# A change to a kernel

A Trainium2 kernel in raw Bass. Each change is traced through the code before it is run; then its result is given, and at the end why.

## The inputs

From the reference program:

~~~python
kernel_name = 'mk_xattn_ffn_d4_seqx_r8_a664a6'
~~~

The reference program's inputs, by name, type and shape:

~~~text
x: float32 [8, 128, 128]
ctx_1024: float32 [8, 128, 128]
mask_Bx1xSxS2_bk0: bool [8, 1, 128, 128]
L0_xattn_Wq: float32 [128, 128]
L0_xattn_Wk: float32 [128, 128]
L0_xattn_Wv: float32 [128, 128]
L0_xattn_Wo: float32 [128, 128]
L0_ffn_Ws: float32 [128, 8]
L0_ffn_bs: float32 [8]
L0_ffn_W1: float32 [8, 128, 512]
L0_ffn_b1: float32 [8, 512]
L0_ffn_W2: float32 [8, 512, 128]
L0_ffn_b2: float32 [8, 128]
L1_xattn_W_q: float32 [128, 128]
L1_xattn_W_k: float32 [128, 128]
L1_xattn_W_v: float32 [128, 128]
L1_xattn_W_proj: float32 [128, 128]
L1_xattn_b_proj: float32 [128]
L1_ffn_w_gate: float32 [384, 128]
L1_ffn_w_up: float32 [384, 128]
L1_ffn_w_down: float32 [128, 384]
L2_xattn_Wq: float32 [128, 128]
L2_xattn_bq: float32 [128]
L2_xattn_Wkv: float32 [128, 256]
L2_xattn_bkv: float32 [256]
L2_xattn_Wo: float32 [128, 128]
L2_xattn_bo: float32 [128]
L2_ffn_centroids: float32 [8, 128]
L2_ffn_ln_g: float32 [8, 128]
L2_ffn_ln_b: float32 [8, 128]
L2_ffn_W1: float32 [8, 128, 512]
L2_ffn_b1: float32 [8, 512]
L2_ffn_W2: float32 [8, 512, 128]
L2_ffn_b2: float32 [8, 128]
L3_xattn_Wq: float32 [16, 128, 8]
L3_xattn_bq: float32 [16, 8]
L3_xattn_Wk: float32 [16, 128, 8]
L3_xattn_bk: float32 [16, 8]
L3_xattn_Wv: float32 [16, 128, 8]
L3_xattn_bv: float32 [16, 8]
L3_xattn_Wo: float32 [128, 128]
L3_xattn_bo: float32 [128]
L3_ffn_routers: float32 [4, 128, 16]
L3_ffn_W1: float32 [16, 128, 512]
L3_ffn_W2: float32 [16, 512, 128]
~~~

## The kernel

This version passes the check below. Parts that the changes do not touch are left out, as marked.

~~~python
import concourse.bass as bass
from concourse import mybir
from contextlib import ExitStack
F32 = mybir.dt.float32
BF16 = mybir.dt.bfloat16
I32 = mybir.dt.int32
U32 = mybir.dt.uint32
U8 = mybir.dt.uint8
ALU = mybir.AluOpType
ACT = mybir.ActivationFunctionType
AX = mybir.AxisListType
P = 128
B = 8
D = 128
# ... lines 15 to 18 left out
KB = 4
PHASES = 2 * 8 + 3
F = 512
# ... lines 22 to 24 left out
E8, E16 = 8, 16
SB = 32
NS = P // SB
XG = 8
# ... lines 29 to 31 left out
NG = GS + GD
# ... lines 33 to 36 left out
RW = 2 * P + 4
PAD_ID = B * P
OLD = [B, NG, NG, NG]
FIRST = NG - 3
NT = 4
BITS = [26, 22, 18, 14, 10, 6, 2, 0]
# ... lines 43 to 65 left out
        self.layer, self.kind, self.E, self.nb = layer, kind, E, nb
        self.before, self.par = before, par
# ... lines 68 to 76 left out
def build(nc, a, out):
    ctx = ExitStack()
    with ctx:
# ... lines 80 to 82 left out
        def S(name):
            if name not in sems:
                sems[name] = ctx.enter_context(nc.semaphore(name))
            return sems[name]
# ... lines 87 to 89 left out
        xn = sb("xn", [P, B, D])
# ... lines 91 to 149 left out
        b2p = sb("b2p", [E8, D])
# ... lines 151 to 161 left out
        erev = sb("erev", [P, E16])
        c1 = sb("c1", [P, E16])
        blocks = sb("blocks", [P, E16 + 1])
        before = sb("before", [P, E16 + 1])
# ... lines 166 to 187 left out
        tok = sb("tok", [P, NG], I32)
# ... lines 189 to 193 left out
        hs = sb("hs", [P, F])
        hT = sb("hT", [P, F])
# ... lines 196 to 210 left out
        ohT = scr[0:E8, 1024:1024 + B * P]
# ... lines 212 to 228 left out
        rows = scr[:, 0:NG * RW].rearrange("p (g c) -> p g c", g=NG)
# ... lines 230 to 237 left out
        padded = sb("padded", [P, NG])
# ... lines 239 to 249 left out
        erevn = wqTf[:, NG * E16:2 * NG * E16].rearrange("p (b e) -> p b e", b=NG)
# ... lines 251 to 259 left out
        psum = ctx.enter_context(nc.psum_tensor("psum", [P, 8, 512], F32))
        bank = [psum[:, n, :] for n in range(8)]
# ... lines 262 to 280 left out
        def pool_attention(pool, L, tiles):
            n0 = B * L
            for i in tiles:
                if i == KB and L in OB:
                    pool.wait_ge(S("ld_bo"), 16 * 5)
                    pool.tensor_tensor(x[:, :, :], x[:, :, :], bo[:, OB[L], :].unsqueeze(1).to_broadcast([P, B, D]), ALU.add
                                       ).then_inc(S("x_biased"), 1)
                for c in range(2):
                    pool.wait_ge(S("k_copied"), 4 * L + 2 * (i // 4) + c + 1)
                    if i >= KB:
                        pool.wait_ge(S(f"weights_ps{c}"), n0 + i - KB + 1)
                    pool.tensor_tensor(Km[:, i % KB, c, :, :], KT[:, c, i, :].unsqueeze(1).to_broadcast([P, 2, P]),
                                       hmask2[:, :].unsqueeze(2).to_broadcast([P, 2, P]), ALU.mult
                                       ).then_inc(S(f"km_ready{c}"), 1)
# ... lines 295 to 298 left out
        def act_attention(act, L):
            n0 = B * L
            def copies(dst, src_sem, done, row, which):
                for n in which:
                    h, c = n // 2, n % 2
                    act.wait_ge(S(src_sem), 4 * L + n + 1)
                    act.activation(dst[:, c, 4 * h:4 * h + 4, :].rearrange("p b k -> p (b k)"), bank[4 + n],
                                   ACT.Identity, bias=bcol[:, row, c:c + 1]).then_inc(S(done), 1)
# ... lines 307 to 336 left out
        def tile_stats(dve, tiles, src):
            for b in tiles:
                last = dve.bn_stats(stats[:, b, :], src[:, b, :])
            return last
        def part_variance(dve, link, n, i, last):
            link(dve, last)
            for b in PARTS[n][i]:
                last = dve.bn_aggr(mv[:, b, :], stats[:, b, :])
            last.then_inc(S("var_ready"), 1)
# ... lines 346 to 356 left out
        def dve_values(dve, L):
            if L > 0:
                dve.wait_ge(S("ld_bo"), 16 * 5)
            for n in range(2):
# ... lines 361 to 363 left out
                if L in VB:
                    for b in range(4):
                        last = dve.tensor_tensor(dst[:, b], src[:, b],
                                                 bv[:, VB[L], :].rearrange("p (h d) -> p h d", h=H), ALU.add)
                else:
                    last = dve.tensor_copy(dst, src)
            last.then_inc(S("v_copied"), 1)
        def dve_attention(dve, link, L):
# ... lines 372 to 419 left out
            for i in range(B + 2):
# ... lines 421 to 431 left out
                if i >= B:
                    dve.wait_ge(S("x_res"), n0 + i - 2)
                    last = tile_stats(dve, [i - 3], x)
# ... lines 435 to 447 left out
                if 2 < i < B:
                    dve.wait_ge(S("x_res"), n0 + i - 2)
                    last = tile_stats(dve, [i - 3], x)
# ... lines 451 to 460 left out
            normalise_tiles(dve, n, 1, x, xn, PARTS[n][1])
        def unread(pe, b, n):
            for _ in range(n):
                pe.matmul(bank[b], identb[:, :], spareb, start=True, stop=True)
# ... lines 465 to 467 left out
        def pe_xnT(pe, m, ready, n):
            for b in range(B):
                if b == ENDED[0].stop:
                    unread(pe, 5, 5)
                pe.wait_ge(S(ready), n + b + 1)
                ins = pe.transpose(bank[b // 4][:, P * (b % 4):P * (b % 4) + P], xn[:, b, :], ident[:, :])
                if b % 4 == 3:
                    ins.then_inc(S("xnT_ps"), 1)
        def pe_attention(pe, L):
# ... lines 477 to 484 left out
            if L == 3:
                pe.wait_ge(S("y_ready"), M0.nb + M1.nb)
                pe.wait_ge(S("hT_copied"), M0.nb + M1.nb)
# ... lines 488 to 491 left out
            def phase(p, n):
# ... lines 493 to 508 left out
                if scoring:
                    for s in (n, n + 2):
                        rows = slice(32 * s, 32 * s + 32)
                        ins = pe.matmul(bank[2 * c + s // 2][:, 2 * P * n:2 * P * n + 2 * P], QT[rows, c, i, :],
                                        Km[rows, i % KB, c, :, :].rearrange("p v k -> p (v k)"),
# ... lines 514 to 516 left out
                if weighing:
                    for v in range(2):
                        for s in (1 - n, 3 - n):
                            rows = slice(32 * s, 32 * s + 32)
                            k = P * (2 * (1 - n) + v)
                            ins = pe.matmul(bank[WU + s // 2][:, k:k + P], Km[rows, j % KB, d, v, :], Qa[rows, d, :],
# ... lines 523 to 568 left out
            def turn_outputs(i):
# ... lines 570 to 572 left out
                elif i + 2 == B:
# ... lines 574 to 584 left out
            def turn(n):
                for b in HALVES[n]:
                    pe.wait_ge(S("xn_ready"), XR[L] + b + 1)
                    ins = pe.transpose(bank[6 * n][:, P * (b % 4):P * (b % 4) + P], xn[:, b, :], ident[:, :])
# ... lines 589 to 597 left out
                                wv[:, L, :], start=True, stop=True)
                if b % 4 == 3:
                    ins.then_inc(S("v_ps"), 1)
            if L == 1:
# ... lines 602 to 607 stand in the diff
            pe.wait_ge(S("k_copied"), 4 * L + 3)
            turn(1)
            pe.wait_ge(S("q_copied"), 4 * L + 1)
            phase(0, 0)
# ... lines 612 to 624 left out
            turn_maxima(0)
            phase(2, 1)
            for i in range(B):
                ahead = i + 1 < B
# ... lines 629 to 634 stand in the diff
                if i > 0:
                    attend(i - 1, 1)
                if i > 1:
                    out_project(i - 2)
                if i == 0 and L > 0:
                    unread(pe, 6, 4)
# ... lines 641 to 645 left out
                phase(2 * i + 4, 1)
                attend(i, 0)
                if ahead and L == 0:
                    turn_maxima(i + 1)
# ... lines 650 to 655 stand in the diff
            out_transpose(B - 2)
            if L == 0:
                pe.wait_ge(S("fill_ready"), 2)
            unread(pe, 0, 2)
            turn_outputs(B - 1)
            out_project(B - 2)
            unread(pe, 0, 4)
            out_transpose(B - 1)
            unread(pe, 0, 2)
            out_project(B - 1)
            unread(pe, 0, 3)
        def steps(nb, first, last, step):
            for j in range(first, last):
                step(j, j % 2, lambda d, j=j: 0 <= j + d < nb)
        def expert(eng, m, j):
            return j
        def pe_blocks(pe, m, pick):
            n0 = m.before
            w1, w2 = W1[m.layer], W2[m.layer]
            def tokens(j, p):
# ... lines 676 to 678 left out
                pe.transpose(bank[0][:, 0:P], xs[:, p, :], ident[:, :]).then_inc(S("xsT_ps"), 1)
            def hidden(j, p):
                e = expert(pe, m, j)
                pe.wait_ge(S("xsT_copied"), n0 + j + 1)
                pe.matmul(bank[1], xsT[:, p, :], w1[:, bass.ds(e * F, F)], start=True, stop=True
                          ).then_inc(S("h_ps"), 1)
            def transposes(j):
# ... lines 686 to 688 left out
                for c in range(FC):
                    ins = pe.transpose(bank[2][:, P * c:P * c + P], hs[:, P * c:P * c + P], ident[:, :])
                ins.then_inc(S("hT_ps"), 1)
            def combine(j, p):
                pe.wait_ge(S("y_ready"), n0 + j + 1)
# ... lines 694 to 697 left out
            def outputs(j, p):
                e = expert(pe, m, j)
                pe.wait_ge(S("hT_copied"), n0 + j + 1)
                if due(n0 + j):
                    pe.wait_ge(S("y_ready"), n0 + j)
                for c in range(FC):
                    ins = pe.matmul(bank[3][:, 0:D], hT[:, P * c:P * c + P], w2[:, bass.ds(e * F + P * c, D)],
# ... lines 705 to 719 left out
            steps(m.nb, -1, m.nb + 2, step)
        def act_blocks(act, m):
            n0 = m.before
            def hidden(j, p):
# ... lines 724 to 726 left out
                act.activation(hs[:, :], hb[:, :], ACT.Gelu_apprx_tanh).then_inc(S("h_ready"), 1)
# ... lines 728 to 730 left out
            steps(m.nb, -1, m.nb + 1, step)
        def dve_blocks(dve, link, m, hots, chosen):
            n0 = m.before
            def copy_hT(j):
# ... lines 735 to 737 left out
                dve.tensor_copy(hT[:, :], bank[2]).then_inc(S("hT_copied"), 1)
            def copy_xsT(j, p):
                dve.wait_ge(S("xsT_ps"), n0 + j + 1)
# ... lines 741 to 743 left out
            def hidden(j):
                e = expert(dve, m, j)
                dve.wait_ge(S("h_ps"), n0 + j + 1)
                bias = b1r[:, bass.ds(e, 1), :].rearrange("p a f -> p (a f)")
                if due(n0 + j):
                    dve.wait_ge(S("h_ready"), n0 + j)
                dve.tensor_tensor(hb[:, :], bank[1], bias, ALU.add).then_inc(S("hb_ready"), 1)
            def outputs(j, p):
                e = expert(dve, m, j)
                bias = b2r[:, e, :]
# ... lines 754 to 757 left out
                dve.tensor_scalar(oh[:, p, :], tokf, idxf[:, bass.ds(j, 1)], rv[:, bass.ds(j, 1)],
                                  ALU.is_equal, ALU.mult)
                dve.tensor_tensor(ys[:, p, :], bank[3][:, 0:D], bias, ALU.add).then_inc(S("y_ready"), 1)
# ... lines 761 to 773 left out
            steps(m.nb, -1, m.nb + 1, step)
# ... lines 775 to 797 left out
        def dve_softmax(dve, link, k, E, bias=None):
            v = lambda t: t[:, 0:B * E].rearrange("p (b e) -> p b e", b=B)
            dve.wait_ge(S("logits"), k.logits + 1)
            if bias is None:
                link(dve, dve.tensor_copy(lg[:, 0:B * E], bank[4][:, 0:B * E]))
            else:
                link(dve, dve.tensor_tensor(v(lg), v(bank[4]), bias.unsqueeze(1).to_broadcast([P, B, E]), ALU.add))
# ... lines 805 to 815 left out
        def pe_choice(pe):
            pe_xnT(pe, 1, "xn_ready", B)
            unread(pe, 5, 3)
# ... lines 819 to 829 left out
            ins.then_inc(S("late_ps"), 1)
            pe.wait_ge(S("tokens_numbered"), 2)
            pe.wait_ge(S("late_copied"), 5)
            for r in range(len(BITS)):
# ... lines 834 to 839 stand in the diff
            pe.wait_ge(S("late_copied"), 6)
            pe.wait_ge(S("pick_step"), 2)
            pe_prefix(pe, E16).then_inc(S("pick_ps"), 1)
            pe.wait_ge(S("tokens_numbered"), 3)
# ... lines 844 to 851 left out
            for e in range(3):
                pick(e)
                if e > 0:
                    unread(pe, 3, 4 * e)
            pe.wait_ge(S("sums_clear"), 1)
            pe_blocks(pe, M0, pick)
        def dve_choice(dve, link):
            dve_softmax(dve, link, M0, E8, bs8[:, :]).then_inc(S("probs"), 1)
            for r, bit in enumerate(BITS):
                dve.tensor_scalar(kv[:, r:r + 1], iotp[:, :], ROWS - 1 if r + 1 < len(BITS) else 3, bit,
                                  ALU.bitwise_and, ALU.logical_shift_left)
            link(dve, dve.memset(lowf[:, 0:1], 0.0))
            for r in range(WHOLE):
                last = dve.tensor_scalar(kvm[:, r:r + 1], kv[:, r + 1:r + 2], -2.0 ** BITS[r], None, ALU.add)
            link(dve, last)
            rows = psum[:, 6:8, :].rearrange("p a n -> p (a n)")
            digit = lambda r: bank[4 + r % 2][:, 400 + r:401 + r]
            dve.wait_ge(S("probsT"), 1)
            def test(r, limit):
                link(dve, dve.tensor_scalar(above, rows, limit.bitcast(F32), None, ALU.is_ge, ALU.add,
                                            accum_out=cnt[:, :]))
                dve.tensor_scalar(enough[:, :], cnt[:, :], CAP - 0.5, 0.25 if r + 1 == len(BITS) else 2.0 ** BITS[r],
                                  ALU.is_ge, ALU.mult).then_inc(S("enough"), 1)
            limit = kv[:, 0:1]
            for r in range(WHOLE):
                test(r, limit)
                if r > 0:
                    link(dve, dve.scalar_tensor_tensor(lowf[:, 0:1], digit(r - 1), -2.0 ** BITS[r - 1], lowf[:, 0:1], ALU.add, ALU.add))
# ... lines 880 to 885 left out
            link(dve, dve.scalar_tensor_tensor(lowf[:, 0:1], digit(r - 1), -2.0 ** BITS[r - 1], lowf[:, 0:1], ALU.add, ALU.add))
            link(dve, dve.tensor_scalar(lowf[:, 1:2], lowf[:, 0:1], -2.0 ** BITS[r], None, ALU.add))
# ... lines 888 to 890 left out
            for r in range(WHOLE + 1, len(BITS)):
                test(r, cand)
                if r + 1 < len(BITS):
                    link(dve, dve.tensor_tensor(base, low, kv[:, r + 1:r + 2], ALU.bitwise_or))
                dve.wait_ge(S("digit_ps"), r + 1)
                link(dve, dve.tensor_scalar(delta, digit(r), -2.0 ** BITS[r], None, ALU.add))
                if r + 1 < len(BITS):
# ... lines 898 to 902 left out
            over = ohb[:, 0:B * E16].rearrange("p (b g e) -> p b g e", b=B, g=2)
# ... lines 904 to 933 left out
            dve.wait_ge(S("combined"), M0.nb)
            def add(n):
                xv = x[:, 4 * n:4 * n + 4, :].rearrange("p b d -> p (b d)")
                dve.tensor_tensor(xv, xv, bank[6 + n], ALU.add).then_inc(S("x_combined"), 1)
                dve.wait_ge(S("x_combined"), n + 1)
            sum_and_normalise(dve, link, XL[1], add)
        def pool_choice(pool, link):
            def gather(j):
                p = j % 2
                if due(j - 1):
                    pool.wait_ge(S("xsT_ps"), j - 1)
                pool.indirect_dma_start(xs[:, p, :], None, xn_d[:, :], bass.IndirectOffsetOnAxis(idx[:, j:j + 1], 0)
# ... lines 946 to 966 left out
        def dve_quantised_weights(dve, link):
            v = wqr[:, :, :].rearrange("p n (k i) -> p (n k) i", i=32)
            wide = lambda t: t[:, :].unsqueeze(2).to_broadcast([P, 36, 32])
            flat = wqr[:, :, :].rearrange("p n k -> p (n k)")
# ... lines 971 to 975 left out
            link(dve, dve.tensor_scalar(flat, flat, WMAX, -WMAX - 1.0, ALU.min, ALU.max))
            link(dve, dve.tensor_scalar(flat, flat, MAGIC, MAGIC, ALU.add, ALU.subtract))
# ... lines 978 to 993 left out
        def act_later_weights(act):
            act.wait_ge(S("late_ps"), 1)
            for n, dst in enumerate((wq[:, 1, :, 0:DH], wk[:, 1, :, 0:DH])):
# ... lines 997 to 1006 left out
        def act_keep(act):
            act.wait_ge(S("late_ps"), 6)
            act.activation(keepT[:, :, :], psum[:, 2:4, :].rearrange("p a (b q) -> p (a b) q", b=4), ACT.Copy, scale=-1.0 / FILL, bias=1.0).then_inc(S("late_copied"), 1)
        def scale_of(k):
            return qs[:, k, :] if k < 3 else qo[:, k - 3, :]
        def dve_scale(dve, link, k, unit=None):
# ... lines 1013 to 1030 left out
        def dve_quantised(dve, link):
# ... lines 1032 to 1043 left out
            def row_max_products(which):
                for n in range(6):
                    dve.wait_ge(S("gu_ps"), 6 * which + n + 1)
                    c, k, h = GU[n] if which == 0 else GU[n // 2 + 3 * (n % 2)]
                    last = dve.tensor_reduce(rs[:, n:n + 1], bank[k], AX.X, ALU.max, apply_absolute_value=True)
# ... lines 1049 to 1058 left out
            for c in range(QC):
# ... lines 1060 to 1062 left out
                last = dve.tensor_reduce(rs[:, c:c + 1], v, AX.X, ALU.max, apply_absolute_value=True)
# ... lines 1064 to 1067 left out
            for c in range(QC):
# ... lines 1069 to 1076 left out
                last = dve.tensor_reduce(rs[:, c:c + 1], v, AX.X, ALU.max, apply_absolute_value=True)
# ... lines 1078 to 1084 left out
            def add(n):
                dve.wait_ge(S("down_ps"), n + 1)
                xv = x[:, 4 * n:4 * n + 4, :].rearrange("p b d -> p (b d)")
                dve.scalar_tensor_tensor(xv, bank[n], qw[:, 0:1], xv, ALU.mult, ALU.add).then_inc(S("x_quantised"), 1)
                dve.wait_ge(S("x_quantised"), n + 1)
            sum_and_normalise(dve, link, XL[2], add)
        def act_quantised(act):
# ... lines 1092 to 1099 left out
            for c in range(1, QC):
                act.activation(QG[:, c, :].rearrange("p (h n) -> p h n", h=2), psum[:, PAIRS[c], :], ACT.Identity,
                               scale=qg[:, 1:2], bias=magic).then_inc(S("gate2_taken"), 1)
            for c in range(QC):
# ... lines 1104 to 1112 left out
                act.activation(QV[:, c, :], QV[:, c, :], ACT.Relu, bias=unmagic).then_inc(S("gate_scaled"), 1)
            act.wait_ge(S("q_scale"), 3)
            for c in range(QC):
                act.activation(QU[:, c, :].rearrange("p (h n) -> p h n", h=2), psum[:, PAIRS[c], :], ACT.Identity,
                               scale=scale_of(2)[:, 1:2], bias=magic).then_inc(S("up_taken"), 1)
# ... lines 1118 to 1132 left out
            act.activation(QV[:, 2, :], QV[:, 2, :], ACT.Identity, bias=unmagic).then_inc(S("act_scaled"), 1)
            act.wait_ge(S("b2_folded_ps"), 1)
            act.activation(b2p[:, :], bank[6][0:E8, P:P + D], ACT.Copy).then_inc(S("b2_folded"), 1)
        def pool_quantised(pool):
            pool.memset(hT[:, :], 0.0).then_inc(S("b1z_clear"), 1)
            pool.memset(hs[:, :], 0.0).then_inc(S("b1z_clear"), 1)
# ... lines 1139 to 1147 left out
        def pe_quantised(pe):
# ... lines 1149 to 1201 left out
            unread(pe, 5, 4)
            turn_b1()
            unread(pe, 5, 4)
            fold_b2(range(E8 - 2))
            unread(pe, 5, 3)
            pe_scale(pe, 4)
            fold_b2(range(E8 - 2, E8))
            for c, n in ((0, 0), (0, 1), (1, 0), (2, 0), (1, 1), (2, 1)):
                if c == 0:
                    pe.wait_ge(S("o_whole"), n + 1)
                elif c == 1:
# ... lines 1213 to 1215 left out
                for b in HALVES[n]:
# ... lines 1217 to 1221 left out
        LAY = [M1] + MC
# ... lines 1223 to 1225 left out
        def chain_group(li, g):
            return LAY[li + 1].before + g
# ... lines 1228 to 1233 left out
        def rows_in(li, g):
            n = g // XG + 1
            if li >= 0:
                n += (NG - g % XG + XG - 1) // XG * li + (NG8 - g % XG + XG - 1) // XG
            return 16 * n
# ... lines 1239 to 1253 left out
        def sp_combined(sp):
            sp.wait_ge(S("rows_out"), 16 * NG8)
# ... lines 1256 to 1259 left out
        def sp_rows(sp, li):
            for g in range(NG):
                sp.wait_ge(S("y_ready"), chain_group(li, g) + 1)
                sp.dma_start(rows_to[li][P * g:P * g + P, :], rows[:, g, :]).then_inc(S("rows_stored"), 16)
        def act_stage(act, li, d):
# ... lines 1265 to 1267 left out
            if d >= len(W2d):
                act.wait_ge(S("y_ps"), chain_group(li, at(li, (d - len(W2d)) // 2)) + 1)
            for u, e in enumerate(staged_experts(mybir.EngineType.Activation, li, d)):
                ins = act.activation(W2d[d % len(W2d)][:, F * u:F * u + F], W2[k.layer][:, bass.ds(e * F, F)], ACT.Copy)
            ins.then_inc(S("w2_staged"), 1)
        def act_steps(act, li, hidden, outputs):
            nb = LAY[li + 1].nb
# ... lines 1275 to 1277 left out
            for t in range(nb + 2):
                if t < nb:
# ... lines 1280 to 1285 left out
        def act_routed(act):
            act_xnT(act, M1.xt)
            for n in range(2):
                act.wait_ge(S("ohT_ps"), n + 1)
                act.activation(ohT[:, 512 * n:512 * n + 512], bank[6 + n][0:E8, :], ACT.Copy).then_inc(S("ohT_copied"), 1)
            for n, dst in enumerate((hs, hT)):
                act.wait_ge(S("bias_ps"), n + 1)
                act.activation(dst[:, :], bank[6 + n], ACT.Copy).then_inc(S("bias_copied"), 1)
            act.wait_ge(S("ld_e2"), 16 * (1 + FC))
            def hidden(g):
                n = chain_group(-1, g)
# ... lines 1297 to 1300 left out
            def outputs(g):
                act.wait_ge(S("y_ps"), chain_group(-1, g) + 1)
                act.activation(ysg[:, g, :], bank[[5, 7][g % 2]][:, 0:D], ACT.Copy).then_inc(S("y_ready"), 1)
            act_steps(act, -1, hidden, outputs)
        def act_layer(act, li):
# ... lines 1306 to 1310 left out
            act.activation(lt[:, 0:nt * E16], lg[:, 0:nt * E16], ACT.Exp).then_inc(S("logits_exp"), 1)
# ... lines 1312 to 1314 left out
            def hidden(g):
                n = chain_group(li, g)
# ... lines 1317 to 1320 left out
            def outputs(g):
                act.wait_ge(S("y_ps"), chain_group(li, g) + 1)
                if g == 0:
                    act.wait_ge(S("wslot_ready"), li + 1)
                act.activation(rows[:, g, 0:D], bank[[5, 7][g % 2]][:, 0:D], ACT.Copy,
                               scale=wslot[:, ORDER[g]:ORDER[g] + 1]).then_inc(S("y_ready"), 1)
            act_steps(act, li, hidden, outputs if li < NT - 1 else None)
        def pool_routed(pool):
# ... lines 1329 to 1335 left out
            def gather(g):
                q = ORDER8[g]
                if g >= XG:
                    pool.wait_ge(S("xsT_ps"), chain_group(-1, g - XG) + 1)
                pool.indirect_dma_start(xsg[:, g % XG, :], None, xn_d[0:B * P + P, :],
                                        bass.IndirectOffsetOnAxis(rowi[:, q:q + 1], 0)
                                        ).then_inc(S(f"rows_in{g % XG}"), 16)
            def scatter(g):
                q = ORDER8[g]
                pool.wait_ge(S("y_ready"), chain_group(-1, g) + 1)
                pool.indirect_dma_start(yb_d[:, :], bass.IndirectOffsetOnAxis(tok[:, q:q + 1], 0),
# ... lines 1347 to 1364 stand in the diff
            pool.wait_ge(S("group1_ready"), k.route + 1)
            pool.tensor_tensor(fromg[:, 0:nt, 0, :], groupn[:, 0:nt, :],
                               offs[:, min(li, 1), 0:nt].unsqueeze(2).to_broadcast([P, nt, NG]), ALU.mult
                               ).then_inc(S("tokg_ready"), 1)
            pool.wait_ge(S("rowi_ready"), k.route + 1)
            if li == 0:
                pool.wait_ge(S("xn_stored"), 64)
            else:
# ... lines 1373 to 1405 stand in the diff
            sf, gr = slotf[:, 0:nt], group[:, 0:nt]
            rows_more = blocks[:, 1:E + 1]
            link(dve, dve.tensor_scalar(rows_more, totals, float(SB), (SB + 1) / 2, ALU.max, ALU.subtract))
# ... lines 1409 to 1411 left out
            link(dve, dve.scalar_tensor_tensor(v(lg), v(rank), OWN + SB, over(c1), ALU.is_ge, ALU.mult))
# ... lines 1413 to 1425 left out
        def dve_stage(dve, li, d):
# ... lines 1427 to 1429 left out
            if d >= len(W1d):
                dve.wait_ge(S("h_ps"), chain_group(li, at(li, (d - len(W1d)) // 2)) + 1)
            if li == 0 and d == 2:
                dve.wait_ge(S("xn_stored"), 64)
            for u, e in enumerate(staged_experts(mybir.EngineType.DVE, li, d)):
                if li < 0:
                    dve.tensor_copy(nbd[:, d // 2, :, 2 * (d % 2) + u:2 * (d % 2) + u + 1], nb1[:, :, bass.ds(e, 1)])
                ins = dve.tensor_copy((W1d if li < 0 else W1x)[d % len(W1d)][:, F * u:F * u + F], W1[k.layer][:, bass.ds(e * F, F)])
# ... lines 1438 to 1440 left out
        def dve_routed(dve, link):
# ... lines 1442 to 1445 left out
            normalise_tiles(dve, 6, 0, xn, xn2, range(B))
# ... lines 1447 to 1450 left out
            link(dve, dve.tensor_tensor(v(lg), v(lg), erev[:, 0:E].unsqueeze(1).to_broadcast([P, B, E]), ALU.mult))
# ... lines 1452 to 1465 left out
            dve.tensor_copy(tok[:, :], bank[4][:, 256:256 + NG]).then_inc(S("tok_ready"), 1)
# ... lines 1467 to 1470 left out
            def copy_xsT(g):
                n = chain_group(-1, g)
                dve.wait_ge(S("xsT_ps"), n + 1)
# ... lines 1474 to 1481 left out
            def copy_hT(g):
                n = chain_group(-1, g)
# ... lines 1484 to 1494 left out
            for t in range(k.nb + 1):
                if t > 0:
                    copy_hT(t - 1)
                if t + 1 < k.nb:
                    copy_xsT(t + 1)
# ... lines 1500 to 1506 stand in the diff
                h = slice(4 * n, 4 * n + 4)
                link(dve, dve.tensor_tensor(x[:, h, :], x[:, h, :], yt[:, h, :], ALU.add))
            sum_and_normalise(dve, link, XL[3], add)
        def dve_choose(dve, link, li, part, tiles):
            E, n, b0 = E16, len(tiles), tiles[0]
# ... lines 1512 to 1518 left out
            if li == 0:
                reversed_ids = erev[:, :].unsqueeze(1).to_broadcast([P, n, E])
            else:
                dve.wait_ge(S("pads_marked"), li)
                reversed_ids = erevn[:, b0:b0 + n, :]
            link(dve, dve.scalar_tensor_tensor(cut(ranked), cut(lg), TIE, reversed_ids, ALU.is_ge, ALU.mult))
            link(dve, dve.tensor_reduce(best.unsqueeze(2), cut(ranked), AX.X, ALU.max))
            return dve.scalar_tensor_tensor(cut(ohb), wide, E16 + 0.5, cut(ranked), ALU.min, ALU.is_equal)
        def dve_layer(dve, link, li):
            k = LAY[li + 1]
            nt = OLD[li]
            E = E16
# ... lines 1531 to 1535 left out
            def copy_xsT(g):
                n = chain_group(li, g)
                dve.wait_ge(S("xsT_ps"), n + 1)
# ... lines 1539 to 1541 left out
            def copy_hT(g):
                n = chain_group(li, g)
# ... lines 1544 to 1547 left out
            def sum_output(g):
                dve.wait_ge(S("y_ps"), chain_group(li, g) + 1)
                dve.scalar_tensor_tensor(rows[:, g, 0:D], bank[[5, 7][g % 2]][:, 0:D], wslot[:, ORDER[g]:ORDER[g] + 1],
                                         rows[:, g, D:2 * D], ALU.mult, ALU.add).then_inc(S("y_ready"), 1)
            if li == 0:
                last = dve_choose(dve, link, li, 0, range(B))
            else:
# ... lines 1555 to 1557 left out
                last = dve_choose(dve, link, li, 1, range(FIRST, NG))
            last.then_inc(S("onehot"), 1)
# ... lines 1560 to 1573 left out
            with nc.allow_low_precision(reason="the sum of two whole numbers, written as a row's number"):
# ... lines 1575 to 1589 left out
            for t in range(k.nb + 1):
                if t > 0:
                    copy_hT(t - 1)
                if t + 1 < k.nb:
# ... lines 1594 to 1599 left out
                if t > 2:
                    if li < NT - 1:
# ... lines 1602 to 1607 left out
            if li == NT - 1:
                for g in range(NG - 2, NG):
                    sum_output(g)
        def pe_hidden(pe, li, g):
            n = chain_group(li, g)
# ... lines 1613 to 1622 left out
        def pe_turn_hidden(pe, li, g):
            n = chain_group(li, g)
# ... lines 1625 to 1630 left out
        def pe_outputs(pe, li, g):
            n = chain_group(li, g)
# ... lines 1633 to 1635 left out
            if g > 1:
                pe.wait_ge(S("y_ready"), n - 1)
                if 0 <= li < NT - 1:
# ... lines 1639 to 1646 left out
        def pe_tokens(pe, li, g, buffer):
            pe.wait_ge(S(f"rows_in{g % XG}"), rows_in(li, g))
            pe.wait_ge(S("xsT_copied"), chain_group(li, g))
            pe.transpose(bank[0][:, 0:P], buffer, ident[:, :]).then_inc(S("xsT_ps"), 1)
        def pe_routed(pe):
            k = M1
            for n in range(2):
                for b in range(4 * n, 4 * n + 4):
                    if b == ENDED[0].stop:
                        unread(pe, 5, 9)
                    pe.wait_ge(S("xn_ready"), 5 * B + b + 1)
                    ins = pe.transpose(bank[n][:, P * (b % 4):P * (b % 4) + P], xn[:, b, :], ident[:, :])
# ... lines 1659 to 1665 stand in the diff
                                identb[:, :], start=True, stop=True)
# ... lines 1667 to 1678 stand in the diff
                pe.matmul(bank[4][:, 256:256 + NG], identb[:, :], blank[:, n, :], start=n == 0, stop=False)
            for b in range(B):
                for n in range(2):
# ... lines 1682 to 1688 stand in the diff
                if t < k.nb:
                    pe_hidden(pe, -1, t)
                if 0 < t <= k.nb:
                    pe_turn_hidden(pe, -1, t - 1)
                if t + 1 < k.nb:
                    pe_tokens(pe, -1, t + 1, xsg[:, (t + 1) % XG, :])
                if t > 1:
                    pe_outputs(pe, -1, t - 2)
        def pe_layer(pe, li):
            k = LAY[li + 1]
            nt = OLD[li]
            E = E16
            def turn_rows(g):
                n = chain_group(li, g)
                pe.wait_ge(S("y_ready"), n + 1)
                pe.transpose(bank[[5, 7][g % 2]][:, P:2 * P], rows[:, g, 0:D], ident[:, :]).then_inc(S("yT_ps"), 1)
# ... lines 1705 to 1712 left out
            if li == 0:
                for n in range(2):
                    for b in range(4 * n, 4 * n + 4):
                        pe.wait_ge(S("xn_ready"), 8 * B + b + 1)
                        ins = pe.transpose(bank[n][:, P * (b % 4):P * (b % 4) + P], xn[:, b, :], ident[:, :])
                    ins.then_inc(S("xnT_ps"), 1)
                pe.wait_ge(S("ld_rw16"), 16)
                unread(pe, 5, 3)
                pe_logits(pe, k, rw16[:, 0, :], E)
                unread(pe, 6, 10)
            else:
                unread(pe, 6, 6)
# ... lines 1725 to 1733 left out
            unread(pe, 6, 18)
            pe.wait_ge(S("tokg_ready"), k.route + 1)
            numbers = bank[4][:, 256:256 + 2 * NG]
            pe.matmul(numbers, identb[:, :], zrow[:, min(li, 1), :], start=True, stop=False)
            for b in range(nt):
                if b % (nt // 2) == 0:
                    pe.wait_ge(S("lane1_ready"), lanes_due(li, b))
                ins = pe.matmul(numbers, lanen[:, :, b], fromg[:, b, :, :].rearrange("p n g -> p (n g)"),
                                start=False, stop=b == nt - 1)
            ins.then_inc(S("tok_ps"), 1)
            unread(pe, 6, 14)
# ... lines 1745 to 1752 left out
            more = li < NT - 1
            pe_tokens(pe, li, 0, rows[:, 0, 0:D])
            for t in range(NG + 1):
# ... lines 1756 to 1759 left out
                if t + 1 < NG:
                    pe_tokens(pe, li, t + 1, rows[:, t + 1, 0:D])
# ... lines 1762 to 1787 left out
        def _(sp):
# ... lines 1789 to 1799 left out
            for n, k in enumerate(["w_gate", "w_up"]):
# ... lines 1801 to 1808 left out
            for n, k in enumerate(["W_q", "W_k", "W_v", "W_proj"]):
                sp.dma_start(wraw[:, 6 + n, :], a["L1_xattn_" + k]).then_inc(S("ld_wt"), 16)
            for n, k in enumerate(["ln_g", "ln_b", "centroids"]):
# ... lines 1812 to 1823 left out
            for n, k in enumerate(["L1_xattn_b_proj", "L2_xattn_bo", "L3_xattn_bo"]):
# ... lines 1825 to 1837 left out
            sp.dma_start(xn_d[B * P:B * P + P, :], hT[:, 0:D]).then_inc(S("spare_cleared"), 16)
# ... lines 1839 to 1841 left out
            with nc.allow_non_contiguous_dma(reason="the numbers beside each row"):
                sp.dma_start(xr_d[0:B * P, 2 * D:RW].rearrange("(b p) c -> p b c", p=P), ids[:, :, :]).then_inc(S("spare_cleared"), 16)
            sp.wait_ge(S("xn_ready"), 2 * B)
            sp.dma_start(xn_d[0:B * P, :].rearrange("(b p) d -> p b d", p=P), xn[:, :, :]).then_inc(S("xn_stored"), 16)
# ... lines 1846 to 1848 left out
            sp.wait_ge(S("y_ready"), M0.nb)
            sp.dma_start(W1[3].rearrange("p (e f) -> p e f", e=E16), a["L3_ffn_W1"].rearrange("e d f -> d e f")
# ... lines 1851 to 1854 left out
            for c in range(FC):
                sp.dma_start(W2[3].rearrange("p (e c d) -> p e c d", e=E16, c=FC)[:, :, c, :],
                             a["L3_ffn_W2"][:, P * c:P * c + P, :].rearrange("e p d -> p e d")).then_inc(S("ld_e3"), 16)
            sp.wait_ge(S("xn_ready"), 9 * B)
            for n, t in enumerate((xn, x)):
                sp.dma_start(xr_d[0:B * P, D * n:D * n + D].rearrange("(b p) d -> p b d", p=P), t[:, :, :]
                             ).then_inc(S("xn_stored"), 16)
            for li in range(NT - 1):
                sp_rows(sp, li)
            sp.wait_ge(S("rows_out"), 16 * (NG8 + NG))
        @block.gpsimd
        def _(pool):
# ... lines 1867 to 1888 left out
            link(pool, pool.affine_select(out=hmask[:, :], in_=hmask[:, :], compare_op=ALU.is_ge, fill=0.0, base=0,
                                          pattern=[[-ROWS, HC]], channel_multiplier=1))
            link(pool, pool.affine_select(out=hmask[:, :], in_=hmask[:, :], compare_op=ALU.is_ge, fill=0.0,
# ... lines 1892 to 1898 left out
            pool.memset(hT[:, :], 0.0).then_inc(S("zero"), 1)
# ... lines 1900 to 1902 left out
                                          pattern=[[1, P]], channel_multiplier=-1))
            pool.tensor_scalar(erev[:, :], iot[:, 0:E16], -1.0, float(E16), ALU.mult, ALU.add)
            pool.tensor_copy(lanes[:, :], iot[:, :])
# ... lines 1906 to 1911 stand in the diff
            pool.memset(blocks[:, 0:1], 0.0)
            pool.tensor_scalar(own[:, :], identb[:, :], OWN, None, ALU.mult)
            pool.memset(ohb[:, :], 0.0)
            pool.memset(padrow[:, 0:2 * D], 0.0)
            pool.memset(padrow[:, 2 * D:RW], float(PAD_ID))
            for n, spare_rows in enumerate((B * P, NG * P)):
# ... lines 1918 to 1920 left out
            link(pool, pool.tensor_scalar(tiles[:, :], iot[:, 0:B], float(P), None, ALU.mult))
            link(pool, pool.tensor_scalar(ids[:, :, :], tiles[:, :].unsqueeze(2).to_broadcast([P, B, RW - 2 * D]), row[:, 0:1], None,
                                          ALU.add))
# ... lines 1924 to 1931 stand in the diff
                    pool.wait_ge(S("xn_ready"), XR[L] + B)
                pool_attention(pool, L, range(first, B))
                if L == 0:
# ... lines 1935 to 1949 left out
                if L == 3:
                    for li in range(NT):
                        pool_layer(pool, link, li)
        @block.scalar
        def _(act):
            act.dma_start(x[:, :, :], a["x"].rearrange("b p d -> p b d")).then_inc(S("ld_x"), 16)
            for n, k in enumerate(["L0_xattn_Wq", "L0_xattn_Wk"]):
# ... lines 1957 to 1963 left out
            for L in range(4):
# ... lines 1965 to 1975 left out
                if L == 3:
                    for li in range(NT):
                        act_layer(act, li)
        @block.vector
        def _(dve):
            link = Link(S("dve_step"))
            dve.wait_ge(S("ld_x"), 16)
            for L in range(4):
                if L == 0:
                    part_variance(dve, link, 0, 0, tile_stats(dve, range(B), x))
                    normalise_tiles(dve, 0, 0, x, xn, range(B))
# ... lines 1987 to 1993 left out
                if L == 2:
                    dve.wait_ge(S("xn_ready"), 6 * B)
                    part_variance(dve, link, 6, 0, tile_stats(dve, range(B), xn))
                    dve_routed(dve, link)
                if L == 3:
                    for li in range(NT):
                        dve_layer(dve, link, li)
        @block.tensor
        def _(pe):
# ... lines 2003 to 2016 left out
            for L in range(4):
# ... lines 2018 to 2026 left out
                if L == 3:
                    for li in range(NT):
                        pe_layer(pe, li)
XL = [0, 2, 4, 7]
HALVES = [range(0, 4), range(4, 8)]
ENDED = [range(0, 6), range(6, 8)]
PARTS = [[range(B)], ENDED, HALVES, ENDED, HALVES, ENDED, [range(B)], HALVES, ENDED]
# ... lines 2034 to 2052 left out
~~~

## The check

Each version is built for the chip and then run in the instruction-level simulator with its race detector on. The run must end, and the outputs must be finite and agree with the reference within bounds. A version can fail by a data race, a semaphore race, a deadlock, NaN or inf, wrong values, a read of memory that it has not written, or a refusal by the build. The simulator fills memory that was never written with NaN and refuses most reads of bytes that still belong to an earlier tile.

## Change 1, to the kernel above

~~~diff
--- before.py
+++ after.py
@@ -602,6 +602,8 @@
                 pe.wait_ge(S("x_combined"), 2)
             for n in range(2, 4):
                 project(wk, ctxT, n).then_inc(S("k_ps"), 1)
+            if L == 3:
+                unread(pe, 0, 16)
             turn(0)
             queries(0)
             queries(1)
@@ -629,6 +631,8 @@
                 phase(2 * i + 3, 0)
                 if ahead and L == 0:
                     mask_zeros(i + 1, 0)
+                if i == B - 1 and L == 1:
+                    unread(pe, 0, 4)
                 if i > 1:
                     out_transpose(i - 2)
                 phase(2 * i + 3, 1)
@@ -650,6 +654,8 @@
                 if i == 0 and L > 0:
                     pe.wait_ge(S("qa_ready"), n0 + 2)
                     unread(pe, 7, 2)
+                if i == B - 1 and L == 1:
+                    unread(pe, 0, 2)
                 if i > 0:
                     turn_outputs(i - 1)
             attend(B - 1, 1)
@@ -834,6 +840,8 @@
                 pe.wait_ge(S("enough"), r + 1)
                 pe.matmul(bank[4 + r % 2][:, 400 + r:401 + r], same[:, :], enough[:, :], start=True, stop=True
                           ).then_inc(S("digit_ps"), 1)
+                if r + 1 < len(BITS):
+                    unread(pe, 3, 4)
             pe.wait_ge(S("pick_step"), 1)
             pe.transpose(bank[4][:, P:2 * P], low.bitcast(F32).to_broadcast([P, P]), ident[:, :]
                          ).then_inc(S("pick_ps"), 1)
@@ -1347,18 +1355,19 @@
                                         ysg[:, g, :], None).then_inc(S("rows_out"), 16)
             for g in range(XG):
                 gather(g)
-            flat = lambda t: t.rearrange("p b d -> p (b d)")
-            pool.tensor_tensor(flat(x[:, :, :]), flat(x[:, :, :]), flat(xn[:, :, :]), ALU.add).then_inc(S("x_plus"), 1)
-            pool.wait_ge(S("x_plus"), 1)
-            for n, bias in enumerate((hs, hT)):
-                pool.wait_ge(S("bias_copied"), n + 1)
-                xv = flat(x[:, 4 * n:4 * n + 4, :])
-                pool.tensor_tensor(xv, xv, bias[:, :], ALU.add).then_inc(S("x_plus"), 1)
+            def plus(n):
+                xv, xnv = (t[:, 4 * (n % 2):4 * (n % 2) + 4, :].rearrange("p b d -> p (b d)") for t in (x, xn))
+                if n > 1:
+                    pool.wait_ge(S("x_plus"), n - 1)
+                    pool.wait_ge(S("bias_copied"), n - 1)
+                pool.tensor_tensor(xv, xv, (xnv, xnv, hs[:, :], hT[:, :])[n], ALU.add).then_inc(S("x_plus"), 1)
             pool.wait_ge(S("tok_ready"), k.route + 1)
             for g in range(k.nb):
                 scatter(g)
                 if g + XG < k.nb:
                     gather(g + XG)
+                elif g < k.nb - XG + 4:
+                    plus(g - (k.nb - XG))
         def pool_layer(pool, link, li):
             k = LAY[li + 1]
             nt = OLD[li]
@@ -1373,33 +1382,44 @@
                 pool.wait_ge(S("rows_stored"), 16 * NG * li)
             def gather(g):
                 q = ORDER[g]
-                if g >= XG:
-                    pool.wait_ge(S("xsT_ps"), chain_group(li, g - XG) + 1)
+                if g >= 4:
+                    pool.wait_ge(S("xsT_ps"), chain_group(li, g - 4) + 1)
                 pool.indirect_dma_start(rows[:, g, :], None, rows_from[li][:, :],
                                         bass.IndirectOffsetOnAxis(rowi[:, q:q + 1], 0)
                                         ).then_inc(S(f"rows_in{g % XG}"), 16)
+            def numbers(g0):
+                for g in range(g0, g0 + 4):
+                    pool.wait_ge(S(f"rows_in{g % XG}"), rows_in(li, g))
+                link(pool, pool.tensor_copy(tok[:, g0:g0 + 4], rows[:, g0:g0 + 4, 2 * D]))
+            def scatter(g):
+                pool.wait_ge(S("y_ready"), chain_group(li, g) + 1)
+                pool.indirect_dma_start(out.rearrange("b p d -> (b p) d"), bass.IndirectOffsetOnAxis(tok[:, g:g + 1], 0),
+                                        rows[:, g, 0:D], None, bounds_check=B * P - 1, oob_is_err=False
+                                        ).then_inc(S("rows_out"), 16)
+            last = li == NT - 1
             for g in range(NG):
                 if g == 2:
                     pool.wait_ge(S("w3_ready"), li + 1)
                     pool.tensor_tensor(wg[:, 0:nt, :, :], groupn[:, 0:nt, :].unsqueeze(3).to_broadcast([P, nt, NG, 3]),
                                        w3[:, 0:nt, :].unsqueeze(2).to_broadcast([P, nt, NG, 3]), ALU.mult
                                        ).then_inc(S("wg_ready"), 1)
+                if last and g == 8:
+                    numbers(0)
                 gather(g)
+                if last and g >= 8:
+                    scatter(g - 8)
+            if last:
+                numbers(4)
+                numbers(8)
+                for g in range(4, NG):
+                    scatter(g)
+                return
             for g in range(NG - XG, NG):
                 pool.wait_ge(S(f"rows_in{g % XG}"), rows_in(li, g))
-            if li < NT - 1:
-                link(pool, pool.tensor_scalar(padded[:, :], rows[:, :, 2 * D], PAD_ID - 0.5, 100.0, ALU.is_ge, ALU.mult))
-                pool.tensor_tensor(erevn, erev[:, :].unsqueeze(1).to_broadcast([P, NG, E16]),
-                                   padded[:, :].unsqueeze(2).to_broadcast([P, NG, E16]), ALU.add
-                                   ).then_inc(S("pads_marked"), 1)
-                return
-            link(pool, pool.tensor_copy(tok[:, :], rows[:, :, 2 * D]))
-            tokens_out = out.rearrange("b p d -> (b p) d")
-            for g in range(NG):
-                pool.wait_ge(S("y_ready"), chain_group(li, g) + 1)
-                pool.indirect_dma_start(tokens_out, bass.IndirectOffsetOnAxis(tok[:, g:g + 1], 0),
-                                        rows[:, g, 0:D], None, bounds_check=B * P - 1, oob_is_err=False
-                                        ).then_inc(S("rows_out"), 16)
+            link(pool, pool.tensor_scalar(padded[:, :], rows[:, :, 2 * D], PAD_ID - 0.5, 100.0, ALU.is_ge, ALU.mult))
+            pool.tensor_tensor(erevn, erev[:, :].unsqueeze(1).to_broadcast([P, NG, E16]),
+                               padded[:, :].unsqueeze(2).to_broadcast([P, NG, E16]), ALU.add
+                               ).then_inc(S("pads_marked"), 1)
         def dve_slots(dve, link, nt, E, rank, totals):
             v = lambda t: t[:, 0:nt * E].rearrange("p (b e) -> p b e", b=nt)
             over = lambda t: t[:, 0:E].unsqueeze(1).to_broadcast([P, nt, E])
@@ -1500,7 +1520,7 @@
                 for d in range(2, 2 * GD):
                     if ready[d] == t:
                         dve_stage(dve, -1, d)
-            dve.wait_ge(S("x_plus"), 3)
+            dve.wait_ge(S("x_plus"), 4)
             dve_values(dve, 3)
             def add(n):
                 dve.wait_ge(S(f"yt_ld{n}"), 16)
@@ -1659,7 +1679,7 @@
                 ins.then_inc(S("xnT_ps"), 1)
             unread(pe, 5, 3)
             pe_logits(pe, k, rw[:, 1, :], E8)
-            unread(pe, 2, 4)
+            unread(pe, 2, 20)
             pe_counts(pe, k, E8)
             for b in range(B):
                 ins = pe.matmul(bank[6 + b // 4][0:E8, P * (b % 4):P * (b % 4) + P], ohb[:, E8 * b:E8 * b + E8],
@@ -1667,12 +1687,13 @@
                 if b % 4 == 3:
                     ins.then_inc(S("ohT_ps"), 1)
             pe.wait_ge(S("b2_folded"), 1)
-            for b in range(B):
-                pe.wait_ge(S("ohT_copied"), b // 4 + 1)
-                ins = pe.matmul(bank[6 + b // 4][:, P * (b % 4):P * (b % 4) + P], ohT[:, P * b:P * b + P], b2p[:, :],
-                                start=True, stop=True)
-                if b % 4 == 3:
-                    ins.then_inc(S("bias_ps"), 1)
+            def biases(n):
+                pe.wait_ge(S("ohT_copied"), n + 1)
+                for b in HALVES[n]:
+                    ins = pe.matmul(bank[6 + n][:, P * (b % 4):P * (b % 4) + P], ohT[:, P * b:P * b + P], b2p[:, :],
+                                    start=True, stop=True)
+                ins.then_inc(S("bias_ps"), 1)
+            biases(0)
             pe.wait_ge(S("lane1_ready"), 1)
             pe.wait_ge(S("tokg_ready"), k.route + 1)
             for n in range(2):
@@ -1682,7 +1703,8 @@
                     ins = pe.matmul(bank[4][:, 256:256 + NG], lane1[:, :, b], tokg[:, b, n, :],
                                     start=False, stop=b == B - 1 and n == 1)
             ins.then_inc(S("tok_ps"), 1)
-            unread(pe, 2, 8)
+            biases(1)
+            unread(pe, 2, 6)
             pe.wait_ge(S("bias_copied"), 2)
             pe_tokens(pe, -1, 0, xsg[:, 0, :])
             for t in range(k.nb + 2):
@@ -1906,6 +1928,7 @@
             pool.tensor_scalar(groups[:, :], iot[:, 0:NG], OWN / P - GS, None, ALU.add)
             pool.tensor_scalar(far[:, :], iot[:, 0:E16], -float(SB), float(SB * (E16 - 1)), ALU.mult, ALU.add)
             pool.tensor_copy(row[:, :], iotp[:, :])
+            pool_attention(pool, 0, range(KB))
             pool.tensor_scalar(blank[:, 0, :], iot[:, 0:NG], float(P), float(B * P), ALU.mult, ALU.add)
             pool.tensor_copy(blank[:, 1, :], iotp[:, 0:1].to_broadcast([P, NG]))
             pool.tensor_scalar(jrow[:, :], iot[0:1, 0:NB], float(SB), None, ALU.mult)
@@ -1924,8 +1947,9 @@
             pool.tensor_scalar(tiles[:, :], iot[:, 0:B], float(P), OWN - P * (B + GS), ALU.mult, ALU.add
                                ).then_inc(S("consts"), 1)
             for L in range(4):
-                first = 1 if L == 3 else 0
-                pool_attention(pool, L, range(first))
+                first = [KB, 0, 0, 1][L]
+                if L > 0:
+                    pool_attention(pool, L, range(first))
                 if L > 0:
                     for i in range(2):
                         pool_rstd(pool, link, XL[L], i)
~~~

### Trace

1. Hunks in order.
   - `pe_attention`: at L == 3, `unread(pe, 0, 16)` before `turn(0)` (bank 0).
   - Two `unread(pe, 0, …)` at i == B-1, L == 1 (bank 0).
   - `pe_choice`: `unread(pe, 3, 4)` after each digit matmul except the last (bank 3).
   - `pool_routed`: four `plus` pieces between scatters replace three adds (x, xn, hs, hT, `x_plus`, `bias_copied`).
   - `pool_layer`: gather throttle from XG to 4; last layer splits the `tok` copy and starts scatters inside the gather loop (rows, tok, `rows_in*`, `y_ready`, `rows_out`).
   - `dve_routed`: `x_plus` wait 3 becomes 4.
   - `pe_routed`: `unread(pe, 2, …)` counts, and `biases(1)` after the `tok_ps` group (banks 6, 7, 4).
   - Pool setup: `pool_attention(pool, 0, range(KB))` moved earlier.

2. L == 3, bank 0. Is an earlier occupant still being read? The last routed user is `pe_tokens`, whose transpose DVE copies to xsT. Hidden work for that group needs this copy, and `pe.wait_ge(S("y_ready"), M0.nb + M1.nb)` precedes the new matmuls. The bank holding the values that `dve_values` reads is unprinted. In layer 2 banks 0 and 1 hold the down products until `add`, which makes bank 0 an unlikely home, though this is not settled.

3. L == 1, i = 7. Phases 17 and 18 exceed the sixteen scoring phases, so no new scores enter bank 0. Tile 7's c = 0 scores went there in phase 14. Weighing tile 7 uses `Qa`, which follows its maxima; the exact wait is left out. No failure is shown here.

4. `pe_choice`, bank 3. Each trip waits `enough` r + 1, writes column 400 + r of bank 4 or 5, then writes bank 3 four times, for r = 0 to 6. Who else uses bank 3 then? `act_keep` waits `late_ps` 6 and reads `psum[:, 2:4, :]`, both banks 2 and 3, into `keepT`, then raises `late_copied`.

5. Which value of `late_copied` stands for that read? PE waits for 5 before the loop and for 6 after it: `pe.wait_ge(S("late_copied"), 5)`, then `for r in range(len(BITS))`, then `pe.wait_ge(S("late_copied"), 6)`. `act_later_weights` starts from `late_ps` 1 and `act_keep` from `late_ps` 6. One copy per late group makes five weight copies and the keep copy the sixth. The waits fit that reading: 5 frees bank 5 for the digits, and 6 frees banks 2 and 3 before the existing `unread(pe, 3, 4 * e)` and the expert blocks. The increments on lines 997 to 1006 are unprinted, so the count is strong inference rather than a reading.

6. Could `enough` order the read anyway? It comes from DVE after `probsT`, a comparison on banks 6 and 7, and the previous digit. No printed line of that chain waits for ACT's keep copy. `tokens_numbered` 2 sits before the wait for 5; its producer is unprinted. With the keep copy as the sixth increment, its `late_ps` also precedes the loop, because everything between the loop and the wait for 6 is printed and raises no `late_ps`. The mask is therefore in bank 3 while r = 0 is followed by four overwriting matmuls. The Trainium skill's PSUM page says a TensorE write and a ScalarE read on one bank and quadrant at once collide, and that engines need semaphores between them. Nothing printed provides one.

7. `plus`. With ten M1 groups (the E8 bound, 39 blocks of 32), gathers 8 and 9 follow scatters 0 and 1; g = 2 to 5 give `plus(0)` to `plus(3)`. `plus(2)` waits `x_plus` 1 and `bias_copied` 1; `plus(3)` waits 2 and 2. Halves match: hs goes to tiles 0 to 3, hT to 4 to 7. DVE asks for `x_plus` 4 only after its group loop, so `y_ready` for groups 2 to 5 does not depend on it. `sum_and_normalise` comes after that wait.

8. `biases(1)`. It waits `ohT_copied` 2, so ACT has left bank 7. ACT then waits `bias_ps` 2 behind the token matmuls. Those need `lane1_ready` and `tokg_ready`; the printed part of `act_routed` up to there produces neither, so no cycle forms. `bias_copied` 2 still guards the first token transpose.

9. `pool_layer`, NG = 12 (47 blocks at most for sixteen experts). `gather(4)` waits the transpose of group 0, and `wg_ready` was issued at g == 2. `gather(11)` waits group 7. Could DVE wait on `pads_marked` too early? Choosing nine tiles needs logits from the ninth output, by which point group 7 has been transposed.

10. Last layer: `numbers(0)` waits `rows_in0` to `rows_in3` before `gather(8)` raises `rows_in0` again, so no wait mixes increments. `scatter(0)` at g = 8 needs y 0, which DVE sums at t = 3 with groups up to 4 or 5 present; `scatter(3)` at g = 11 needs about group 7. `numbers(4)` and `numbers(8)` write other `tok` columns than scatters 0 to 3 read, and y fills columns 0 to 127 while the number is column 256. The removed `rows_in` waits return inside `numbers`.

11. The early `pool_attention` covers i = 0 to 3 = KB - 1, so neither the `weights_ps` wait nor the `x_biased` branch is reached. It waits `k_copied`. If that depended on a Pool constant set later, a cycle would arise; the K projection shows no such need, but parts of the setup are unprinted.

12. Ranking: the strongest suspicion is bank 3 in the digit loop, written under `late_copied` 5 when the wait for 6 appears to release it. It would be an unordered PE write against ACT's keep read, met in the first layer's routing, before any of the later changes. The forecast is a data race. The unprinted increment count leaves room for a pass.

Verdict before the run: it fails with a data race (chance of passing: 27 in 100).

### Result

The version failed with a data race.

~~~text
PsumBankConflict: PSUM bank conflict (core 0): PE WRITE(psum) and the earlier Activation READ(psum) both use PSUM bank 3, partitions 0-31, and nothing orders them: the earlier instruction is Activation instruction #62 and engine PE is only synchronized with Activation instructions through #61.
Prior Instruction I-1097 : ACT Activation wait:S[late_ps]>=6 out=[dt.bfloat16@lanesx_set:[[1536, 128], [1, 1024]]] in=[dt.float32@psum_set+1024:[[4096, 128], [1, 1024]], 1, 0.0000000000000000000000000000007888609052210118, 0] func=ActivationFunctionType.Copy  update:S[late_copied]++1
Current Instruction I-8322 :  PE Matmult out=[dt.float32@psum_set+1536:[[4096, 128], [1, 512]]] in=[dt.bfloat16@fill_set:[[1024, 128], [1, 512]], dt.bfloat16@identb_set:[[128, 128], [1, 128]]] start_tensor_calc=True stop_tensor_calc=True tile_size=(128, 128) tile_position=(0, 0) 
~~~

## Trying a fix

Step 6 found this. The PE Matmult into bank 3 is the new `unread(pe, 3, 4)`; Activation #62 is `act_keep`, the sixth `late_copied`, while PE is synchronized through #61. PE must wait for 6 before the first added write.

~~~diff
--- before.py
+++ after.py
@@ -842,4 +842,5 @@
                           ).then_inc(S("digit_ps"), 1)
                 if r + 1 < len(BITS):
+                    pe.wait_ge(S("late_copied"), 6)
                     unread(pe, 3, 4)
             pe.wait_ge(S("pick_step"), 1)
~~~

The wait orders all seven groups of bank 3 writes after the keep copy. No cycle is expected: the copy needs `late_ps` 6, which is raised before the loop, and the first digit matmul still precedes the wait. The remaining risk is a second fault hidden behind this one: the sixteen bank 0 writes at L == 3, those at L == 1, or the split last layer. That risk is moderate, because the readers of bank 0 are partly left out. Chance of passing: 72 in 100.

The patched version passed the check.

The run confirms that the wait for 6 clears the reported conflict and causes no deadlock in the simulator; the patched version was not run on a chip. It cures the fault and keeps every filler. The digit matmuls from r = 1 on now also follow the keep copy, an overlap given up. Raising the wait before the loop from 5 to 6 would also order it, but would hold the first digit too. That the keep copy is the sixth increment, and that `late_ps` 6 precedes the loop, rests on left-out lines. No run tested the other hunks alone.

## Why change 1 failed

A wait on a count covers only the increments up to that count, so the wait for 5 does not order a PE write after a read whose end is the sixth increment. In the printed lines before the change, PE next wrote bank 3 after the loop, behind the wait for 6.

A run on a chip could go wrong. The Trainium skill's PSUM page says an overlapping TensorE write and ScalarE read raises `PSUM_COLLISION` and spoils the read. A later read would find the keep mask overwritten.

The trace in hindsight. Step 6 decided it, with step 5's count; both hold. The message settles that the wait for 5 does not cover the keep read and that `enough` does not order it. Steps 2, 3 and 11 rested partly on left-out lines. The patched version, which keeps the L == 3, L == 1 and early `pool_attention` edits, passed in the simulator, so no conflict was found there. Step 9's 47 blocks give 12 groups of four, and step 7's 39 give 10, consistent with the printed ranges. No second fault was named.

To carry over. When filler matmuls are added to a PE stretch, list each other engine's last access to the chosen PSUM bank, read or write, and check that PE has already waited for that access's increment or for one ordered after it. A wait for one count less does not cover it. Check also that no value still needed lies in the bytes that the fillers overwrite, and that the next access by another engine waits for the fillers.
